# A change to a kernel

A Trainium2 kernel in raw Bass. Each change is traced through the code before it is run; then its result is given, and at the end why.

## The inputs

The reference program's inputs, by name, type and shape:

~~~text
L0_attn_x: float32 [4, 1024, 1024]
L0_attn_Wq: float32 [1024, 1024]
L0_attn_Wv: float32 [1024, 1024]
L0_attn_Wg: float32 [1024, 1024]
L0_attn_Wo: float32 [1024, 1024]
L0_attn_beta: float32 [16]
L0_attn_ln_g: float32 [1024]
L0_attn_ln_b: float32 [1024]
L0_ffn_router_w: float32 [64, 1024]
L0_ffn_w1: float32 [64, 384, 1024]
L0_ffn_v1: float32 [64, 384, 1024]
L0_ffn_w2: float32 [64, 384, 1024]
~~~

## The kernel

This version passes the check below. Parts that the changes do not touch are left out, as marked.

~~~python
from contextlib import ExitStack
import numpy as np
import concourse.bass as bass
from concourse import mybir
F32 = mybir.dt.float32
F32R = mybir.dt.float32r
I32 = mybir.dt.int32
ALU = mybir.AluOpType
ACT = mybir.ActivationFunctionType
AX_X = mybir.AxisListType.X
P = 128
TB = 512
NT = TB // P
# ... lines 14 to 21 left out
def build(nc, x, proj_w, ew, router, lam_in, g_in, b_in, out, batches, seq, experts):
    D = x.shape[1]
    KC = D // P
    FF = ew.shape[3] * 4 // (KC * 2)
    FC = FF // P
    NTOK = batches * seq
    NB = NTOK // TB
    assert seq == 2 * TB and KC == 8 and experts == (NB - 2) * EPB + EARLY + 1 and experts <= SEL
    PW = ew.shape[3]
    PK = KC // 4
    assert PW == PK * 2 * FF == FC * (D // 2)
    XW = D + SEL
    HT = 2 * TB * batches
    NPJ = 4 * KC
    RN = 1.0 / D
    ctx = ExitStack()
    with ctx:
        sem_of = {}
        def sem(name):
            sem_of[name] = ctx.enter_context(nc.semaphore(name))
            return sem_of[name]
        top = [0]
# ... lines 44 to 46 left out
        def place(name, shape, dt, at=None):
            size = int(np.prod(shape[1:])) * 4
            if at is None:
                at = top[0]
                top[0] += size
            assert at + size <= slab_bytes, (name, at, size)
            t = nc.alloc_sbuf_tensor_at(name, shape, dt, offset=slab_at + at, align_bytes=4)
            return t
        ident = place("ident", [P, P], F32)
# ... lines 56 to 68 left out
        half = place("half", [P, 4], F32)
        xT_hi = place("xT_hi", [P, KC, TB], F32R)
        xT_lo = place("xT_lo", [P, KC, TB], F32R)
        at_y = top[0]
        yb = place("yb", [P, KC, TB], F32)
        z_lo = place("z_lo", [P, KC, TB], F32R, at_y)
        at_g = top[0]
        gb = place("gb", [P, KC, TB], F32)
        z_hi = place("z_hi", [P, KC, TB], F32R, at_g)
        pw_raw = place("pw_raw", [P, 2, KC, P], F32)
        pw_hi = place("pw_hi", [P, 2, KC, P], F32R)
        pw_lo = place("pw_lo", [P, 2, KC, P], F32R)
        st = place("st", [P, TB], F32)
        sq = place("sq", [P, TB], F32)
        y_sum = place("y_sum", [P, TB], F32)
        q_sum = place("q_sum", [P, TB], F32)
# ... lines 85 to 92 stand in the diff
        ew_lo = place("ew_lo", [P, 3, PW], F32R)
        xg = place("xg", [P, XW], F32)
        gT_hi = place("gT_hi", [P, KC, P], F32R)
        gT_lo = place("gT_lo", [P, KC, P], F32R)
        sh = place("sh", [P, FF], F32)
        hh = place("hh", [P, FF], F32)
        hT_hi = place("hT_hi", [P, FC, P], F32R)
        hT_lo = place("hT_lo", [P, FC, P], F32R)
        ys = place("ys", [P, D], F32)
        end_e = top[0]
        top[0] = at_e
        at_x = top[0]
        xt = place("xt", [P, 8, D], F32)
        pw2_hi = place("pw2_hi", [P, 2, KC, P], F32R, at_x)
        pw2_lo = place("pw2_lo", [P, 2, KC, P], F32R, at_x + 2 * KC * P * 4)
        rt_hi = place("rt_hi", [P, 2, KC, P], F32R)
# ... lines 109 to 111 left out
        key_iota = place("key_iota", [P, HT // 2], I32, top[0] - HT * 4)
# ... lines 113 to 126 left out
        sm = place("sm", [P, 2, NT], F32)
        nmr = place("nmr", [P, 2, NT], F32)
        top8 = place("top8", [P, 8], F32)
        ln2 = place("ln2", [P, 2, KC], F32)
        ln2_hi = place("ln2_hi", [P, 2, KC], F32R)
        ln6 = place("ln6", [P, KC, P], F32)
        l1 = place("l1", [P, SLOTS], F32)
        l2 = place("l2", [SEL, 2 * SLOTS], F32)
        lf = place("lf", [SEL, SLOTS], F32)
        ka = place("ka", [P, SEL], I32)
        kb = place("kb", [P, SEL], I32)
        kc = place("kc", [P, SEL], I32)
        assert top[0] <= slab_bytes, top[0]
        psX = ctx.enter_context(nc.psum_tensor("psX", [P, 2, TB], F32))
        psH = ctx.enter_context(nc.psum_tensor("psH", [P, 2, TB], F32))
        psY = ctx.enter_context(nc.psum_tensor("psY", [P, 2, TB], F32))
# ... lines 143 to 148 stand in the diff
        s_vconst = sem("s_vconst")
        s_lam = sem("s_lam")
        s_rhi, s_rlo = sem("s_rhi"), sem("s_rlo")
        s_xld = [sem(f"s_xld{u}") for u in range(8)]
        s_xst = [sem(f"s_xst{u}") for u in range(8)]
        s_wst = sem("s_wst")
        s_spare = sem("s_spare")
        s_x0, s_x1 = sem("s_x0"), sem("s_x1")
        s_rw = sem("s_rw")
        s_bn = sem("s_bn")
        s_nm = sem("s_nm")
# ... lines 160 to 165 stand in the diff
        s_shf = sem("s_shf")
        s_ex = sem("s_ex")
        s_tk = sem("s_tk")
        s_wm = sem("s_wm")
        s_mT = sem("s_mT")
        s_key = sem("s_key")
        s_ext = sem("s_ext")
        s_l1 = sem("s_l1")
        s_l2 = sem("s_l2")
        s_mrg = sem("s_mrg")
        s_lf = sem("s_lf")
        s_lfT = sem("s_lfT")
        s_ix = sem("s_ix")
        s_pw = [sem(f"s_pw{u}") for u in range(2)]
        s_pwhi, s_pwlo = sem("s_pwhi"), sem("s_pwlo")
        s_pj = sem("s_pj")
# ... lines 182 to 184 left out
        s_st0 = sem("s_st0")
        s_sq = sem("s_sq")
        s_sum0 = sem("s_sum0")
        s_sum = sem("s_sum")
        s_smm = sem("s_smm")
        s_col = sem("s_col")
        s_rsy = sem("s_rsy")
        s_tT = sem("s_tT")
        s_t6 = sem("s_t6")
        s_ln = sem("s_ln")
        s_lnT = sem("s_lnT")
        s_l6 = sem("s_l6")
        s_sh = sem("s_sh")
        s_t = sem("s_t")
        s_z = sem("s_z")
        s_zhi, s_zlo = sem("s_zhi"), sem("s_zlo")
# ... lines 201 to 207 stand in the diff
        s_ewu = sem("s_ewu")
        s_gi = sem("s_gi")
        s_g = sem("s_g")
        s_w = sem("s_w")
        s_gT = sem("s_gT")
        s_ghi, s_glo = sem("s_ghi"), sem("s_glo")
        s_si = sem("s_si")
        s_hh = sem("s_hh")
        s_hT = sem("s_hT")
        s_hhi, s_hlo = sem("s_hhi"), sem("s_hlo")
        s_ys = sem("s_ys")
        s_sci = sem("s_sci")
        s_sc = sem("s_sc")
        s_passed = sem("s_passed")
        N_PAR = 3
        NTILE = NTOK // P
# ... lines 224 to 239 left out
        def phases(eng, block):
            with eng.Fori(2, NB - 1) as j:
                block(j, first_expert(j), False)
            block(NB - 1, first_expert(NB - 1), True)
        def each_vq(eng, body):
            with eng.Fori(0, KC // 2) as mm:
                body(mm)
        def each_out(eng, last, body):
            if last:
                with eng.Fori(0, KC // 2 - 2) as mm:
                    body(mm, True, True)
                body(KC // 2 - 2, False, True)
                body(KC // 2 - 1, False, False)
            else:
                with eng.Fori(0, KC // 2) as mm:
                    body(mm, True, True)
# ... lines 256 to 261 stand in the diff
            return range(2 * g, 2 * g + 2) if g < 2 else range(NT * (g - 1), NT * g)
        ROUNDS_OUT = (0, 1, 2, 2)
        ROUNDS_VQ = (3, 3, 3, 2)
        MERGE_G = (2, 2, 2, 2, 2, 2, 2, 2)
        def wait_alone(eng, semaphore, value):
            eng.wait_ge(semaphore, value)
            eng.sem_inc(s_passed, 1)
        block = ctx.enter_context(nc.Block())
        @block.sync
        def _(sp):
            def load_x(k):
                sp.dma_start(xt[:, k % 8, :], x[bass.ds(k * P, P), :]).then_inc(s_xld[k % 8], 16)
            def load_proj(j, r, known=False):
                if not known:
                    sp.wait_ge(s_pwlo, NPJ * j + r - 1)
                sp.dma_start(pw_raw[:, r % 2, :, :].rearrange("p k c -> p (k c)"),
                             proj_w[r, :, :]).then_inc(s_pw[r % 2], 16)
            def copy_x(i):
                sp.dma_start(out[bass.ds(i * P, P), :], x[bass.ds(i * P, P), :]
                             ).then_inc(s_x0 if i < NT else s_x1, 16)
            def store_w(q):
                wait_alone(sp, s_wm, q + 1)
                for s in range(NT):
# ... lines 285 to 290 stand in the diff
                                 ).then_inc(s_xst[(k + 1) % 8], 16)
                if 8 <= k + 7 < NTILE:
                    sp.wait_ge(s_xst[(k - 1) % 8], 16 * ((k - 1) // 8 + 1))
                    wait_alone(sp, s_pT, k)
                    load_x(k + 7)
                if k % NT == 0 and k >= 2 * NT:
                    store_w(k // NT - 2)
            def load_piece(e, c, n_prev=None):
# ... lines 299 to 306 stand in the diff
            def load_first(e):
# ... lines 308 to 315 stand in the diff
            load_proj(0, 1, True)
            sp.dma_start(r_raw[:, :, :], router).then_inc(s_rw, 16)
            for k in range(NT, 2 * NT):
                load_x(k)
            sp.dma_start(lam[:, :], lam_in).then_inc(s_par, 16)
            sp.dma_start(ln_g[:, :], g_in).then_inc(s_par, 16)
            sp.dma_start(ln_b[:, :], b_in).then_inc(s_par, 16)
            for k in range(-1, NT):
                router_step(k)
            load_proj(0, 2)
            load_proj(0, 3)
            for p in range(2 * KC):
                load_proj(0, p + 4)
                for k in tiles_under(p):
                    router_step(k)
                if 8 <= p < 8 + NT:
                    copy_x(p - 8)
            for m in range(KC):
# ... lines 334 to 344 stand in the diff
                    store_w(NB - 1)
                next_xn(0, mm)
                for w in range(2):
                    load_proj(0, 3 * KC + 2 * mm + w + 4)
                for i in range(2):
                    copy_x(copied + 2 * mm + i)
            copied += KC
            for mm in range(KC // 2):
                for a in range(2, 6):
                    load_proj(1, 4 * mm + a + 2)
                    copy_x(copied + 5 * mm + a - 2)
                copy_x(copied + 5 * mm + 4)
            assert copied + 5 * KC // 2 == NTILE
            sp.wait_ge(s_l1, SLOTS // 8)
            sp.dma_start(l2[:, SLOTS:2 * SLOTS], l1[SEL:2 * SEL, :]).then_inc(s_l2, 16)
            for m in range(2, KC + 2):
                load_proj(1, 2 * KC + m + 2)
            for mm in range(KC // 2):
# ... lines 363 to 369 stand in the diff
                if mm > 0:
                    load_rest(mm)
                for w in range(2):
                    load_proj(1, 3 * KC + 2 * mm + w + 4)
                if mm == 0:
                    load_rest(0)
                    load_first(1)
                else:
                    load_first(mm + 1)
            def run(j, e0, last):
                def vq(mm):
                    for a in range(2, 6):
                        if a == 4:
                            load_rest(e0 + mm + 1)
                        sp.wait_ge(s_pwlo, n1(j, mm, a) + 1)
                        sp.dma_start(pw_raw[:, a % 2, :, :].rearrange("p k c -> p (k c)"),
                                     proj_w[4 * mm + a + 2, :, :]).then_inc(s_pw[a % 2], 16)
                    load_first(e0 + mm + 2)
                each_vq(sp, vq)
                for m in range(2, KC + 2):
                    sp.wait_ge(s_pwlo, ng(j, m) + 1)
                    sp.dma_start(pw_raw[:, m % 2, :, :].rearrange("p k c -> p (k c)"),
# ... lines 392 to 401 left out
                def outp(mm, loads, splits):
                    if not last:
                        next_xn(j, mm)
                    load_rest(e0 + 7 + mm)
                    for w in range(2, 4):
                        if loads:
                            sp.wait_ge(s_pwlo, n2(j, mm, w) + 1)
                            sp.dma_start(pw_raw[:, w % 2, :, :].rearrange("p k c -> p (k c)"),
# ... lines 410 to 412 left out
                each_out(sp, last, outp)
            phases(sp, run)
        @block.gpsimd
        def _(pool):
            pool.sem_inc(s_sum, 1)
            pool.memset(ident[:, :], 0.0).then_inc(s_const, 1)
            pool.wait_ge(s_const, 1)
            pool.affine_select(out=ident[:, :], in_=ident[:, :], compare_op=ALU.not_equal, fill=1.0, base=0,
# ... lines 421 to 438 left out
            def gather(e):
                pool.tensor_copy(g_idx[:, :], idx[:, bass.ds(e, 1)]).then_inc(s_gi, 1)
                wait_alone(pool, s_gi, e + 1)
                pool.indirect_dma_start(xg[:, :], None, scratch,
                                        bass.IndirectOffsetOnAxis(ap=g_idx[:, 0:1], axis=0)
# ... lines 444 to 448 left out
            def scatter(e, adds):
                wait_alone(pool, s_sc, 16 * (e + 1))
                wait_alone(pool, s_acc, 16 * (adds + 2))
                pool.tensor_copy(s_idx[:, :], idx[:, bass.ds(e, 1)]).then_inc(s_sci, 1)
                pool.wait_ge(s_sci, e + 1)
                wait_alone(pool, s_ys, e + 1)
                pool.indirect_dma_start(out, bass.IndirectOffsetOnAxis(ap=s_idx[:, 0:1], axis=0),
# ... lines 456 to 469 left out
            def z_lo_of(j, m):
                pool.wait_ge(s_zhi, KC * j + m + 1)
                pool.tensor_tensor(z_lo[:, m, :], yb[:, m, :], z_hi[:, m, :].bitcast(F32),
                                   ALU.subtract).then_inc(s_zlo, 1)
            def add_out(j, mm):
                wait_alone(pool, s_go, 16 * j + 8 + 2 * mm + 2 + 2)
                pool.dma_start(out[bass.ds(j * TB, TB), bass.ds(mm * 2 * P, 2 * P)]
                               .rearrange("(t p) c -> p t c", p=P), ot[:, bass.ds((mm % 2) * NT, NT), :],
# ... lines 478 to 494 left out
            for mm in range(KC // 2):
                wait_alone(pool, s_acc, 16 * (mm + 2))
                add_out(0, mm)
            wait_alone(pool, s_smm, 1)
            clear_sums(1)
            for mm in range(KC // 2):
                for h in range(2):
                    add_sums(1, mm, h)
            inv_std_y(1)
            for m in range(KC - 1):
                z_lo_of(1, m)
            pool.wait_ge(s_x1, 16 * (NTILE - NT))
            for mm in range(KC // 2):
                if mm == 0:
                    pool.wait_ge(s_ix, 5)
# ... lines 510 to 516 stand in the diff
                    scatter(mm - 1, KC // 2 + mm)
                    gather_next(mm)
                    wait_alone(pool, s_sc, 16 * (mm + 1))
                add_out(1, mm)
                if mm == 0:
                    gather_next(0)
            def run(j, e0, last):
                wait_alone(pool, s_smm, j)
                clear_sums(j)
                def vq(mm):
                    add_sums(j, mm, 0)
                    scatter(e0 + mm, 4 * j)
                    gather_next(e0 + mm + 1)
                    add_sums(j, mm, 1)
                each_vq(pool, vq)
                inv_std_y(j)
# ... lines 533 to 541 left out
                    if splits:
                        gather_next(e0 + 7 + mm)
                    wait_alone(pool, s_sc, 16 * (e0 + 6 + mm + 2))
                    add_out(j, mm)
                each_out(pool, last, outp)
            phases(pool, run)
            scatter(experts - 1, 4 * NB)
            pool.wait_ge(s_sc, 16 * (experts + 1))
        @block.scalar
        def _(act):
            act.sem_inc(s_go, 2)
            def normalize(k):
                act.wait_ge(s_nm, group_of(k) + 1)
                c = slice(k % NT, k % NT + 1)
                act.activation(xt[:, k % 8, :], xt[:, k % 8, :], ACT.Identity, bias=nmr[:, k // NT % 2, c],
                               scale=rs[:, k // NT % 2, c]).then_inc(s_xn, 1)
# ... lines 558 to 565 stand in the diff
            def logits_lo(q):
                act.wait_ge(s_rt, q + 1)
                act.activation(lg_lo[:, q % 2, :, :], psY[:, q % 2, :].rearrange("p (s e) -> p s e", e=2 * SEL)
                               [:, :, SEL:2 * SEL], ACT.Copy).then_inc(s_lgl, 1)
            def router_step(k):
                if k % NT == 2 and k > NT:
                    exp_of(k // NT - 1)
                turned_hi(k)
                if k + 1 < NTILE:
                    normalize(k + 1)
                if k % NT == 1 and k > NT:
                    logits_lo(k // NT - 1)
            def proj_hi(n, slot, hf, used, dst=pw_hi):
                act.wait_ge(s_pw[slot], 16 * (hf + 1))
                if used is not None:
                    act.wait_ge(s_pj, used)
                act.activation(dst[:, slot, :, :], pw_raw[:, slot, :, :], ACT.Copy).then_inc(s_pwhi, 1)
            def piece_hi(e, c, used=True):
# ... lines 584 to 586 left out
                act.activation(ew_hi[:, c % 3, :], ew_raw[:, c % 3, :], ACT.Copy).then_inc(s_ewhi, 1)
            def silu_h(e):
                act.wait_ge(s_ewu, PIECES * e + 4)
                act.activation(sh[:, :], psH[:, 0, 0:FF], ACT.Silu).then_inc(s_si, 1)
            def hT_hi_of(e):
                act.wait_ge(s_hT, e + 1)
                act.activation(hT_hi[:, :, :].rearrange("p f c -> p (f c)"), psX[:, 0, 0:FF],
                               ACT.Copy).then_inc(s_hhi, 1)
            def y_out(e, part=None):
# ... lines 596 to 598 left out
                for h in range(2) if part is None else (part,):
                    wait_alone(act, s_ewu, PIECES * e + 5 + h)
                    o = act.activation(ys[:, h * TB:(h + 1) * TB], psY[:, h, :], ACT.Copy,
                                       scale=w_tab[:, bass.ds(e, 1)])
                if part != 0:
                    o.then_inc(s_ys, 1)
            def gT_hi_of(e):
                wait_alone(act, s_g, 16 * (e + 1))
                act.activation(w_tab[:, bass.ds(e, 1)], xg[:, bass.ds(e + D, 1)], ACT.Copy).then_inc(s_w, 1)
                act.wait_ge(s_gT, e + 1)
                act.activation(gT_hi[:, :, :], chunks(psX), ACT.Copy).then_inc(s_ghi, 1)
# ... lines 610 to 620 left out
            def rows6(j):
                act.wait_ge(s_tT, j + 1)
                act.activation(tok6T[:, :], psH[:, 1, :], ACT.Copy).then_inc(s_t6, 1)
            def z_hi_of(j, m):
                act.wait_ge(s_z, KC * j + m + 1)
                act.activation(z_hi[:, m, :], yb[:, m, :], ACT.Copy).then_inc(s_zhi, 1)
            def out_copy(j, mm, w):
# ... lines 628 to 630 left out
                for t in (2 * w, 2 * w + 1):
                    o = act.activation(ot[:, bass.ds((mm % 2) * NT + t, 1), :].rearrange("p a c -> p (a c)"), psA[:, w, (t % 2) * 2 * P:(t % 2 + 1) * 2 * P], ACT.Copy,
# ... lines 633 to 646 left out
            act.activation(r_hl[:, :, 0:SEL], r_raw[:, :, :], ACT.Copy).then_inc(s_rhi, 1)
# ... lines 648 to 660 left out
            act.wait_ge(s_lnT, 1)
            act.activation(ln6T[:, :, :], chunks(psH), ACT.Copy).then_inc(s_l6, 1)
            for m in range(KC):
                proj_next(0, 2 * KC + m + 2)
                gate(0, m)
                if m == 1:
                    rows6(0)
                router_step(NTILE - KC + m)
                if m == 2:
                    z_hi_of(0, 0)
                if m >= 2:
                    z_hi_of(0, m - 1)
            z_hi_of(0, KC - 1)
            def out_weights(mm):
                for w in range(2):
                    r = 3 * KC + 2 * mm + w
# ... lines 677 to 686 stand in the diff
                    logits_lo(NB - 1)
                take_xT(0, mm)
                out_copy(0, mm, 0)
                if mm == 0:
                    exp_of(NB - 1)
                out_copy(0, mm, 1)
            for mm in range(KC // 2):
                proj_next(1, 4 * mm + 2)
                proj_next(1, 4 * mm + 3)
                square(1, mm, 0)
                proj_next(1, 4 * mm + 4)
                proj_next(1, 4 * mm + 5)
                square(1, mm, 1)
            for m in range(KC):
                proj_next(1, 2 * KC + m + 2)
                gate(1, m)
# ... lines 703 to 734 left out
            def run_out(j, e, mm, splits, last):
                hT_hi_of(e)
                if not last:
# ... lines 738 to 753 left out
            def run(j, e0, last):
                def vq(mm):
                    e = e0 + mm
                    S = lambda a: proj_hi(None, a % 2, half1(j, mm, a), n1(j, mm, a) - 1)
# ... lines 758 to 816 left out
                each_out(act, last, lambda mm, loads, splits: run_out(j, e0 + 6 + mm, mm, splits, last))
# ... lines 818 to 821 left out
        def _(dve):
            dve.sem_inc(s_vq, 2)
            dve.memset(half[:, :], -0.5).then_inc(s_vconst, 1)
            def stats_tile(k):
                dve.wait_ge(s_xld[k % 8], 16 * (k // 8 + 1))
                for i in range(2):
                    o = dve.bn_stats(bn[:, k // NT % 2, k % NT, i, :], xt[:, k % 8, i * TB:(i + 1) * TB])
                if k == tiles_of(group_of(k))[-1]:
                    o.then_inc(s_bn, 1)
            def stats_of(g):
                wait_alone(dve, s_bn, 3 * g + 1)
                h, c = tiles_of(g)[0] // NT % 2, slice(tiles_of(g)[0] % NT, tiles_of(g)[-1] % NT + 1)
                for k in tiles_of(g):
                    o = dve.bn_aggr(mv[:, h, k % NT, :], bn[:, h, k % NT, :, :].rearrange("p a b -> p (a b)"))
                o.then_inc(s_bn, 1)
                dve.wait_ge(s_bn, 3 * g + 2)
                dve.tensor_scalar(ve[:, h, c], mv[:, h, c, 1], EPS, None, ALU.add).then_inc(s_bn, 1)
            def shift_of(g):
                dve.wait_ge(s_rs, g + 1)
                h, c = tiles_of(g)[0] // NT % 2, slice(tiles_of(g)[0] % NT, tiles_of(g)[-1] % NT + 1)
                dve.scalar_tensor_tensor(nmr[:, h, c], mv[:, h, c, 0], -1.0, rs[:, h, c], ALU.mult,
                                         ALU.mult).then_inc(s_nm, 1)
            def low(k):
                dve.wait_ge(s_phi, k + 1)
                c = slice(k * P, (k + 1) * P)
                dst, hi = (xT_lo[:, :, c], xT_hi[:, :, c]) if k < NT else (rt_lo[:, k % 2, :, :],
                                                                         rt_hi[:, k % 2, :, :])
                ps = psX if k % 2 == 0 or k >= NTILE - KC else psH
                dve.tensor_tensor(dst, chunks(ps), hi.bitcast(F32), ALU.subtract).then_inc(s_plo, 1)
            def take_logits(q):
                dve.wait_ge(s_lgl, q + 1)
                dve.tensor_tensor(lg[:, :, :], psY[:, q % 2, :].rearrange("p (s e) -> p s e", e=2 * SEL)
                                  [:, :, 0:SEL], lg_lo[:, q % 2, :, :], ALU.add).then_inc(s_tk, 1)
            def top8_of(q):
                E = experts
                own = lambda i: dve.wait_ge(s_tk, TKS * q + i)
                own(1)
                for s in range(NT):
                    o = dve.max(m8[:, s, :], lg[:, s, 0:E])
                o.then_inc(s_tk, 1)
                own(2)
                dve.tensor_tensor(shf[:, :, :], lg[:, :, :], m8[:, :, 0:1].to_broadcast([P, NT, SEL]),
                                  ALU.subtract).then_inc(s_shf, 1)
                for s in range(NT):
                    o = dve.match_replace(rep[:, s, 0:E], m8[:, s, :], lg[:, s, 0:E], NEG)
                o.then_inc(s_tk, 1)
                own(3)
                dve.tensor_scalar(mk[:, :, q % 2 * SEL:q % 2 * SEL + E], rep[:, :, 0:E], NEG, None,
# ... lines 870 to 892 left out
            def router_step(k):
                if k % NT == NT - 1 and k + 1 < NTILE:
                    shift_of(group_of(k + 1))
                low(k)
                if k + 5 < NTILE:
                    stats_tile(k + 5)
                if k % NT == 2 and k + 2 < NTILE:
# ... lines 900 to 907 left out
            def find8(src, into, n, steps, copied):
                dve.max(top8[0:src.shape[0], :], src).then_inc(steps, 1)
                dve.wait_ge(steps, 2 * n + 1)
                dve.tensor_copy(into[:, bass.ds(n * 8, 8)], top8[0:src.shape[0], :]).then_inc(copied, 1)
# ... lines 912 to 914 left out
            def proj_lo(n, slot, dst=(pw_hi, pw_lo)):
                dve.wait_ge(s_pwhi, n + 1)
                dve.tensor_tensor(dst[1][:, slot, :, :], pw_raw[:, slot, :, :], dst[0][:, slot, :, :].bitcast(F32),
                                  ALU.subtract).then_inc(s_pwlo, 1)
            def piece_lo(e, c):
                dve.wait_ge(s_ewhi, PIECES * e + c + 1)
                dve.tensor_tensor(ew_lo[:, c % 3, :], ew_raw[:, c % 3, :], ew_hi[:, c % 3, :].bitcast(F32),
                                  ALU.subtract).then_inc(s_ewlo, 1)
            def hidden(e):
                dve.wait_ge(s_si, e + 1)
                dve.tensor_tensor(hh[:, :], psH[:, 1, 0:FF], sh[:, :], ALU.mult).then_inc(s_hh, 1)
# ... lines 926 to 929 left out
            def hT_lo_of(e):
                dve.wait_ge(s_hhi, e + 1)
                dve.tensor_tensor(hT_lo[:, :, :].rearrange("p f c -> p (f c)"), psX[:, 0, 0:FF],
                                  hT_hi[:, :, :].rearrange("p f c -> p (f c)").bitcast(F32),
                                  ALU.subtract).then_inc(s_hlo, 1)
            def gT_lo_of(e):
                dve.wait_ge(s_ghi, e + 1)
                dve.tensor_tensor(gT_lo[:, :, :], chunks(psX), gT_hi[:, :, :].bitcast(F32),
                                  ALU.subtract).then_inc(s_glo, 1)
            def scan(j, mm, h):
# ... lines 940 to 942 left out
                dve.tensor_tensor_scan(st[:, :], lam[:, bass.ds(m, 1)].to_broadcast([P, TB]), psA[:, 0, :],
                                       start[:, bass.ds(m, 1)], ALU.mult, ALU.add).then_inc(s_vq, 1)
            def times_q(j, mm, h):
# ... lines 946 to 949 left out
                dve.tensor_copy(carry[:, bass.ds(m, 1)], st[:, TB - 1:TB]).then_inc(s_car, 1)
            def shift_in(j, m):
                dve.wait_ge(s_sh, KC * j + m + 1)
                ps = psH if isinstance(j, int) and j == 0 else psY
                dve.scalar_tensor_tensor(yb[:, m, :], yb[:, m, :], ln_g[:, m:m + 1], ps[:, m % 2, :],
# ... lines 955 to 959 left out
            def token_var(j):
                own = lambda i: dve.wait_ge(s_col, CS * j + i)
                dve.wait_ge(s_smm, j + 1)
                dve.tensor_scalar(col[:, 0:2, :], psH[:, 0, 0:2 * NT].rearrange("p (i t) -> p i t", t=NT),
# ... lines 964 to 967 left out
                dve.tensor_tensor(col[:, 2, :], col[:, 1, :], col[:, 2, :], ALU.subtract).then_inc(s_col, 1)
                own(3)
                dve.tensor_scalar(col[:, 3, :], col[:, 2, :], 0.0, EPS, ALU.max, ALU.add).then_inc(s_col, 1)
            def token_six(j):
# ... lines 972 to 975 left out
                dve.tensor_copy(col_hi[:, :, :], col[:, 0:2, :]).then_inc(s_col, 1)
                own(6)
                six = tok6[:, :, 0:6].rearrange("p t (i r) -> p i t r", r=3)
                hi = col_hi[:, :, :].bitcast(F32)
                for r in range(2):
                    dve.tensor_copy(six[:, :, :, r], hi)
                dve.tensor_tensor(six[:, :, :, 2], col[:, 0:2, :], hi, ALU.subtract).then_inc(s_col, 1)
            def lo_z7(j):
                dve.wait_ge(s_zhi, KC * (j + 1))
                dve.tensor_tensor(z_lo[:, KC - 1, :], yb[:, KC - 1, :], z_hi[:, KC - 1, :].bitcast(F32),
                                  ALU.subtract).then_inc(s_zlo7, 1)
            def starts(j):
                dve.wait_ge(s_car, KC * j + 1)
                dve.tensor_scalar(start[:, :], carry[:, :], keep[:, bass.ds(j, 1)], None,
                                  ALU.mult).then_inc(s_st0, 1)
                wait_alone(dve, s_st0, j + 1)
# ... lines 992 to 998 stand in the diff
            stats_of(0)
            stats_tile(2)
            shift_of(0)
            stats_tile(3)
            stats_of(1)
            dve.memset(carry[:, :], 0.0).then_inc(s_car, 1)
            dve.memset(idx[:, :], 0)
            dve.memset(ones[:, :], 1.0)
            shift_of(1)
            for b in range(NB):
                dve.memset(keep[:, b:b + 1], float(b % 2))
            dve.memset(wt[:, :, :, :], 0.0)
            dve.memset(tok6[:, :, :], 0.0)
            low(0)
            stats_tile(4)
# ... lines 1014 to 1019 left out
            dve.tensor_tensor(r_hl[:, :, SEL:2 * SEL], r_raw[:, :, :], r_hl[:, :, 0:SEL].bitcast(F32),
                              ALU.subtract).then_inc(s_rlo, 1)
# ... lines 1022 to 1037 left out
            hi = ln2_hi[:, :, :].bitcast(F32)
            for r in (0, 2):
                dve.tensor_copy(six[:, :, :, r], hi)
            dve.tensor_tensor(six[:, :, :, 1], ln2[:, :, :], hi, ALU.subtract).then_inc(s_ln, 1)
# ... lines 1042 to 1056 left out
            for m in range(KC):
# ... lines 1058 to 1072 left out
                router_step(NTILE - KC + m)
# ... lines 1074 to 1143 left out
            dve.tensor_scalar(ka[:, :], psX[:, 0, 0:SEL], -1.0, float(2 * HT), ALU.mult,
# ... lines 1145 to 1170 left out
            def run_out(j, e, mm, splits, last):
                hT_lo_of(e)
                if not last:
# ... lines 1174 to 1184 left out
            def run(j, e0, last):
                starts(j)
                def vq(mm):
                    e = e0 + mm
                    S = lambda a: proj_lo(n1(j, mm, a), a % 2)
# ... lines 1190 to 1242 left out
                gate_in(j, 7)
                piece_lo(e + 2, 3)
                lo_z7(j)
                piece_lo(e + 2, 4)
                piece_lo(e + 2, 5)
                hidden(e + 2)
                each_out(dve, last, lambda mm, loads, splits: run_out(j, e0 + 6 + mm, mm, splits, last))
            phases(dve, run)
            hT_lo_of(experts - 1)
        @block.tensor
        def _(pe):
            def three(dst, l_hi, l_lo, r_hi_, r_lo_, first, last):
                pe.matmul(dst, l_hi, r_hi_, start=first, stop=False)
                pe.matmul(dst, l_hi, r_lo_, start=False, stop=False)
                return pe.matmul(dst, l_lo, r_hi_, start=False, stop=last)
            pe.wait_ge(s_const, 2)
            def turn_tile(k):
# ... lines 1260 to 1267 stand in the diff
                                     xt[:, k % 8, c * P:(c + 1) * P], ident[:, :])
                o.then_inc(s_pT, 1)
            def logits(k):
                q, s = k // NT, k % NT
                pe.wait_ge(s_plo, k + 1)
                if k == 0:
                    pe.wait_ge(s_rlo, 1)
                if s == 0 and q >= 2:
                    pe.wait_ge(s_tk, TKS * (q - 2) + 1)
                    if q % 2 == 1:
                        pe.wait_ge(s_key, q // 2)
                for c in range(KC):
                    for i in range(2):
                        t = (xT_hi, xT_lo)[i][:, c, k * P:(k + 1) * P] if k < NT else (rt_hi, rt_lo)[i][:, k % 2, c, :]
                        o = pe.matmul(psY[:, q % 2, s * 2 * SEL:(s + 1) * 2 * SEL], t, r_hl[:, c, :],
                                      start=c == 0 and i == 0, stop=c == KC - 1 and i == 1)
                if s == NT - 1:
                    o.then_inc(s_rt, 1)
            def masks_turn(b):
                pe.wait_ge(s_tk, TKS * (2 * b + 1) + 4)
                for s in range(NT):
                    o = pe.transpose(psY[:, 1, s * P:(s + 1) * P], mk[:, s, :], ident[:, :])
                o.then_inc(s_mT, 1)
            def router_step(k):
                if k < NTILE:
# ... lines 1293 to 1296 left out
            def proj(n, bank, slot, hi, lo):
                pe.wait_ge(s_pwlo, n + 1)
                for k in range(KC):
                    o = three(psA[:, bank, :], pw_hi[:, slot, k, :], pw_lo[:, slot, k, :], hi[:, k, :],
                              lo[:, k, :], k == 0, k == KC - 1)
                o.then_inc(s_pj, 1)
            def vq_proj(j, mm, a):
# ... lines 1304 to 1306 left out
                proj(n1(j, mm, a), a % 2, a % 2, xT_hi, xT_lo)
            def g_proj(j, m):
# ... lines 1309 to 1312 left out
                proj(ng(j, m), m % 2, m % 2, xT_hi, xT_lo)
# ... lines 1314 to 1331 left out
            def gather_turn(e):
                pe.wait_ge(s_g, 16 * (e + 1))
                for k in range(KC):
                    o = pe.transpose(psX[:, k // 4, (k % 4) * P:(k % 4 + 1) * P], xg[:, k * P:(k + 1) * P],
                                     ident[:, :])
                o.then_inc(s_gT, 1)
            def hidden_mm(e, parts=range(4)):
                for c in parts:
# ... lines 1340 to 1342 left out
                    for kk in range(PK):
                        k = PK * c + kk
                        for w in range(2):
                            cols = slice((2 * kk + w) * FF, (2 * kk + w + 1) * FF)
                            o = three(psH[:, w, 0:FF], gT_hi[:, k, :], gT_lo[:, k, :], ew_hi[:, c % 3, cols],
                                      ew_lo[:, c % 3, cols], k == 0, k == KC - 1)
                    o.then_inc(s_ewu, 1)
            def hidden_turn(e):
                pe.wait_ge(s_hh, e + 1)
                for f in range(FC):
                    o = pe.transpose(psX[:, 0, f * P:(f + 1) * P], hh[:, f * P:(f + 1) * P], ident[:, :])
                o.then_inc(s_hT, 1)
            def output_mm(e, halves=range(2)):
                for h in halves:
# ... lines 1357 to 1360 left out
                    for f in range(FC):
                        cols = slice(f * TB, (f + 1) * TB)
                        o = three(psY[:, h, :], hT_hi[:, f, :], hT_lo[:, f, :], ew_hi[:, c % 3, cols],
                                  ew_lo[:, c % 3, cols], f == 0, f == FC - 1)
                    o.then_inc(s_ewu, 1)
            def token_sums(j):
                pe.wait_ge(s_sum, KC * (j + 1) + 1)
                for i, t in enumerate((y_sum, q_sum)):
                    for s in range(NT):
                        o = pe.matmul(psH[:, 0, i * NT + s:i * NT + s + 1], t[:, s * P:(s + 1) * P],
                                      ones[:, 0:1], start=True, stop=True)
                o.then_inc(s_smm, 1)
            def token_turn(j):
                pe.wait_ge(s_col, CS * j + 7)
                for t in range(NT):
                    o = pe.transpose(psH[:, 1, t * P:(t + 1) * P], tok6[:, t, :], ident[:, :])
                o.then_inc(s_tT, 1)
            def shift(j, m):
                if m > 1:
                    pe.wait_ge(s_t, KC * j + m - 1)
# ... lines 1381 to 1392 stand in the diff
            logits(0)
            turn_tile(3)
            logits(1)
            logits(2)
            pe.wait_ge(s_plo, NT)
            for p in range(2 * KC):
                vq_proj(0, p // 4, p % 4)
                for k in tiles_under(p):
                    router_step(k)
            pe.wait_ge(s_ln, 3)
            pe.wait_ge(s_plo, NTILE - KC)
            for k in range(KC):
                o = pe.transpose(psH[:, k // 4, (k % 4) * P:(k % 4 + 1) * P], ln6[:, k, :], ident[:, :])
            o.then_inc(s_lnT, 1)
            for m in range(KC):
                g_proj(0, m)
                if m == 0:
                    pe.wait_ge(s_l6, 1)
                    token_sums(0)
                elif m == 1:
                    token_turn(0)
                elif m == 2:
                    pe.wait_ge(s_t6, 1)
                    shift(0, 0)
                    shift(0, 1)
                else:
                    shift(0, m - 1)
                router_step(NTILE - KC + m)
            shift(0, KC - 1)
            router_step(NTILE)
            for mm in range(KC // 2):
                if mm == 1:
# ... lines 1425 to 1433 stand in the diff
                for a in range(4):
                    vq_proj(1, mm, a)
            for m in range(KC):
                g_proj(1, m)
                if m == 0:
                    token_sums(1)
                elif m == 1:
                    token_turn(1)
                elif m == 2:
                    pe.wait_ge(s_t6, 2)
                    shift(1, 0)
                    shift(1, 1)
                else:
                    shift(1, m - 1)
            shift(1, KC - 1)
            out_proj(1, 0, 0, (0,))
# ... lines 1450 to 1463 stand in the diff
            out_proj(1, 1, 1, (1,))
            output_mm(0)
            gather_turn(1)
            hidden_mm(1)
# ... lines 1468 to 1475 stand in the diff
                out_proj(j, mm, 1, (1,))
                hidden_mm(e + 1)
            run_out(1, 1, 2, False)
            run_out(1, 2, 3, False)
            def run(j, e0, last):
                wait_alone(pe, s_xlo, 4 * j)
                def vq(mm):
                    e = e0 + mm
                    vq_proj(j, mm, 0)
                    vq_proj(j, mm, 1)
                    hidden_turn(e)
                    vq_proj(j, mm, 2)
                    output_mm(e)
                    gather_turn(e + 1)
                    vq_proj(j, mm, 3)
                    hidden_mm(e + 1)
# ... lines 1492 to 1522 left out
                each_out(pe, last, lambda mm, loads, splits: run_out(j, e0 + 6 + mm, mm, last))
# ... lines 1524 to 1526 left out
def kernel(L0_attn_x, L0_attn_Wq, L0_attn_Wv, L0_attn_Wg, L0_attn_Wo, L0_attn_beta, L0_attn_ln_g,
# ... lines 1528 to 1530 left out
    B, S, D = L0_attn_x.shape
    E, F, _ = L0_ffn_w1.shape
    K, H = D // P, L0_attn_beta.shape[0]
    NB = B * S // TB
# ... lines 1535 to 1540 left out
    down = np.asarray(L0_ffn_w2).reshape(E, F // P, P, 2, D // 2).transpose(0, 3, 2, 1, 4).reshape(E, 2, P, -1)
# ... lines 1542 to 1545 left out
    beta = np.ascontiguousarray(np.repeat(np.asarray(L0_attn_beta), D // H).reshape(K, P).T)
    arrays = {
        "x": np.ascontiguousarray(np.asarray(L0_attn_x).reshape(B * S, D)), "proj_w": steps, "ew": ew,
# ... lines 1549 to 1551 left out
    aps = {n: nc.dram_tensor(n + "_dram", a.shape, F32, kind="ExternalInput").ap() for n, a in arrays.items()}
    out = nc.dram_tensor("out_dram", (B * S, D), F32, kind="ExternalOutput").ap()
# ... lines 1554 to 1556 left out
    return r.results[0]["out_dram"].reshape(B, S, D)
~~~

## The check

Each version is built for the chip and then run in the instruction-level simulator with its race detector on. The run must end, and the outputs must be finite and agree with the reference within bounds. A version can fail by a data race, a semaphore race, a deadlock, NaN or inf, wrong values, a read of memory that it has not written, or a refusal by the build. The simulator fills memory that was never written with NaN and refuses most reads of bytes that still belong to an earlier tile.

## Change 1, to the kernel above

~~~diff
--- before.py
+++ after.py
@@ -85,8 +85,10 @@
         tok6 = place("tok6", [P, NT, P], F32)
         tok6T = place("tok6T", [P, TB], F32R)
         ln6T = place("ln6T", [P, KC, P], F32R)
-        xn = place("xn", [P, D], F32)
+        xn = place("xn", [P, KC, P], F32)
+        at_o = top[0]
         ot = place("ot", [P, 2 * NT, 2 * P], F32)
+        xraw = place("xraw", [P, 2, KC, P], F32, at_o)
         at_e = top[0]
         ew_raw = place("ew_raw", [P, 3, PW], F32)
         ew_hi = place("ew_hi", [P, 3, PW], F32R)
@@ -143,6 +145,7 @@
         psA = ctx.enter_context(nc.psum_tensor("psA", [P, 2, TB], F32))
         chunks = lambda ps: ps[:, :, :].rearrange("p a (b c) -> p (a b) c", c=P)
         scratch = nc.dram_tensor("xn_scratch", (NTOK + P, XW), F32).ap()
+        turned = nc.dram_tensor("xn_turned", (NTOK // P + 1, P, D), F32).ap()
         unused = nc.dram_tensor("unused", (2, P, 4), F32).ap()
         s_par = sem("s_par")
         s_const = sem("s_const")
@@ -160,6 +163,8 @@
         s_rs = sem("s_rs")
         s_xn = sem("s_xn")
         s_pT = sem("s_pT")
+        s_praw = sem("s_praw")
+        s_tst = [sem(f"s_tst{u}") for u in range(2)]
         s_phi, s_plo = sem("s_phi"), sem("s_plo")
         s_rt = sem("s_rt")
         s_lgl = sem("s_lgl")
@@ -201,7 +206,6 @@
         s_zlo7 = sem("s_zlo7")
         s_acc = sem("s_acc")
         s_xnl = sem("s_xnl")
-        s_xT = sem("s_xT")
         s_xhi, s_xlo = sem("s_xhi"), sem("s_xlo")
         s_ew = [sem(f"s_ew{u}") for u in range(3)]
         s_ewhi, s_ewlo = sem("s_ewhi"), sem("s_ewlo")
@@ -256,6 +260,8 @@
         def tiles_under(p):
             per = (0, 1, 2, 3, 5)
             return range(4 + 5 * (p // 4) + per[p % 4], 4 + 5 * (p // 4) + per[p % 4 + 1])
+        def bank_of(k):
+            return psX if k % 2 == 0 or k >= NTILE - KC else psH
         def group_of(k):
             return k // 2 if k < NT else k // NT + 1
         def tiles_of(g):
@@ -285,6 +291,10 @@
                     sp.dma_start(scratch[bass.ds((NT * q + s) * P, P), D:XW],
                                  wt[:, q % 2, s, :]).then_inc(s_wst, 16)
             def router_step(k):
+                if k > NT:
+                    wait_alone(sp, s_praw, k - NT)
+                    sp.dma_start(turned[k - 1, :, :], xraw[:, (k - 1) % 2, :, :].rearrange("p k c -> p (k c)")
+                                 ).then_inc(s_tst[(k - 1) % 2], 16)
                 if k + 1 < NTILE:
                     wait_alone(sp, s_xn, k + 2)
                     sp.dma_start(scratch[bass.ds((k + 1) * P, P), 0:D], xt[:, (k + 1) % 8, :]
@@ -299,8 +309,9 @@
                 if n_prev is not None:
                     sp.wait_ge(s_ewlo, n_prev)
                 sp.dma_start(ew_raw[:, c % 3, :], ew[e, c, :, :]).then_inc(s_ew[c % 3], 16)
-            def load_xn(row):
-                sp.dma_start(xn[:, :], scratch[bass.ds(row, P), 0:D]).then_inc(s_xnl, 16)
+            def load_xn(tile):
+                sp.dma_start(xn[:, :, :].rearrange("p k c -> p (k c)"),
+                             turned[bass.ds(tile, 1), :, :].rearrange("a p c -> p (a c)")).then_inc(s_xnl, 16)
             def load_rest(e, cs=range(3)):
                 for c in cs:
                     load_piece(e, 3 + c, PIECES * e + 1 + c)
@@ -308,8 +319,8 @@
                 for c in range(3):
                     load_piece(e, c, PIECES * e - 2 + c)
             def next_xn(j, mm):
-                sp.wait_ge(s_xT, 4 * j + mm + 1)
-                load_xn((j + 1) * TB + (mm + 1) * P)
+                sp.wait_ge(s_xlo, 4 * j + mm + 1)
+                load_xn((j + 1) * NT + mm + 1)
             for k in range(NT):
                 load_x(k)
             load_proj(0, 0, True)
@@ -334,11 +345,14 @@
                 load_proj(0, 2 * KC + m + 4)
                 router_step(NTILE - KC + m)
             router_step(NTILE)
+            sp.dma_start(turned[NTILE, :, :], xt[:, 7, :]).then_inc(s_spare, 16)
             sp.dma_start(scratch[NTOK:NTOK + P, 0:D], xt[:, 7, :]).then_inc(s_spare, 16)
             sp.dma_start(scratch[NTOK:NTOK + P, D:XW], wt[:, 0, 0, :]).then_inc(s_spare, 16)
             for u in range(8):
                 sp.wait_ge(s_xst[u], 16 * (NTILE // 8))
-            load_xn(TB)
+            for u in range(2):
+                sp.wait_ge(s_tst[u], 16 * (NTILE - NT) // 2)
+            load_xn(NT)
             copied = NT
             for mm in range(KC // 2):
                 if mm == 1:
@@ -363,7 +377,7 @@
                 if mm == 0:
                     sp.wait_ge(s_ix, 5)
                     sp.wait_ge(s_wst, 16 * NTILE)
-                    sp.wait_ge(s_spare, 32)
+                    sp.wait_ge(s_spare, 48)
                     for c in range(3):
                         load_piece(0, c)
                 next_xn(1, mm)
@@ -510,7 +524,7 @@
                     pool.wait_ge(s_wst, 16 * NTILE)
                     for u in range(8):
                         pool.wait_ge(s_xst[u], 16 * (NTILE // 8))
-                    pool.wait_ge(s_spare, 32)
+                    pool.wait_ge(s_spare, 48)
                     gather(0)
                     wait_alone(pool, s_acc, 16 * (KC // 2 + 2))
                 else:
@@ -558,8 +572,11 @@
             def turned_hi(k):
                 act.wait_ge(s_pT, k + 1)
                 dst = xT_hi[:, :, k * P:(k + 1) * P] if k < NT else rt_hi[:, k % 2, :, :]
-                ps = psX if k % 2 == 0 or k >= NTILE - KC else psH
-                act.activation(dst, chunks(ps), ACT.Copy).then_inc(s_phi, 1)
+                act.activation(dst, chunks(bank_of(k)), ACT.Copy).then_inc(s_phi, 1)
+                if k >= NT:
+                    if k >= NT + 2:
+                        wait_alone(act, s_tst[k % 2], 16 * ((k - NT) // 2))
+                    act.activation(xraw[:, k % 2, :, :], chunks(bank_of(k)), ACT.Copy).then_inc(s_praw, 1)
             def exp_of(q):
                 act.wait_ge(s_shf, q + 1)
                 act.activation(ex[:, :, :], shf[:, :, :], ACT.Exp).then_inc(s_ex, 1)
@@ -677,10 +694,12 @@
                     proj_hi(None, w, r // 2, None if mm == 1 else n2(0, mm - 2, 1) + 1,
                             pw2_hi if mm % 2 else pw_hi)
             def take_xT(j, mm):
-                act.wait_ge(s_xT, 4 * j + mm + 1)
-                act.activation(xT_hi[:, :, bass.ds(mm * P, P)], chunks(psH), ACT.Copy).then_inc(s_xhi, 1)
+                act.wait_ge(s_xnl, 16 * (4 * j + mm + 1))
+                act.activation(xT_hi[:, :, bass.ds(mm * P, P)], xn[:, :, :], ACT.Copy).then_inc(s_xhi, 1)
             for u in range(4):
                 act.wait_ge(s_xst[u], 16 * (NTILE // 8))
+            for u in range(2):
+                act.wait_ge(s_tst[u], 16 * (NTILE - NT) // 2)
             for mm in range(KC // 2):
                 out_weights(mm + 1)
                 if mm == 0:
@@ -992,7 +1011,7 @@
             def xT_lo_of(j, mm):
                 dve.wait_ge(s_xhi, 4 * j + mm + 1)
                 c = bass.ds(mm * P, P)
-                dve.tensor_tensor(xT_lo[:, :, c], chunks(psH), xT_hi[:, :, c].bitcast(F32),
+                dve.tensor_tensor(xT_lo[:, :, c], xn[:, :, :], xT_hi[:, :, c].bitcast(F32),
                                   ALU.subtract).then_inc(s_xlo, 1)
             stats_tile(0)
             stats_tile(1)
@@ -1260,8 +1279,11 @@
                 pe.wait_ge(s_xn, k + 1)
                 if k >= NTILE - KC:
                     pe.wait_ge(s_plo, k)
+                    pe.wait_ge(s_praw, k - NT)
                 elif k >= 2:
                     pe.wait_ge(s_plo, k - 1)
+                    if k >= NT + 2:
+                        pe.wait_ge(s_praw, k - 1 - NT)
                 ps = psX if k % 2 == 0 or k >= NTILE - KC else psH
                 for c in range(KC):
                     o = pe.transpose(ps[:, c // 4, (c % 4) * P:(c % 4 + 1) * P],
@@ -1381,12 +1403,6 @@
                 ps = psH if isinstance(j, int) and j == 0 else psY
                 pe.matmul(ps[:, m % 2, :], ln6T[:, m, :], tok6T[:, :], start=True, stop=True
                           ).then_inc(s_sh, 1)
-            def xn_turn(j, mm):
-                pe.wait_ge(s_xnl, 16 * (4 * j + mm + 1))
-                for k in range(KC):
-                    o = pe.transpose(psH[:, k // 4, (k % 4) * P:(k % 4 + 1) * P],
-                                     xn[:, k * P:(k + 1) * P], ident[:, :])
-                o.then_inc(s_xT, 1)
             turn_tile(0)
             turn_tile(1)
             turn_tile(2)
@@ -1425,9 +1441,6 @@
                     masks_turn(NB // 2 - 1)
                 weights = (pw2_hi, pw2_lo) if mm % 2 else (pw_hi, pw_lo)
                 out_proj(0, mm, 0, weights=weights)
-                if mm > 0:
-                    pe.wait_ge(s_xlo, mm)
-                xn_turn(0, mm)
                 out_proj(0, mm, 1, weights=weights)
             wait_alone(pe, s_xlo, 4)
             for mm in range(KC // 2):
@@ -1450,14 +1463,10 @@
             pe.wait_ge(s_lf, 1 + SLOTS // 8)
             pe.transpose(psX[:, 0, 0:SEL], lf[:, :], ident[0:SEL, 0:SEL]).then_inc(s_lfT, 1)
             out_proj(1, 0, 0, (1,))
-            xn_turn(1, 0)
             out_proj(1, 0, 1)
             pe.wait_ge(s_ix, 5)
             gather_turn(0)
-            pe.wait_ge(s_xlo, 5)
-            xn_turn(1, 1)
             out_proj(1, 1, 0)
-            pe.wait_ge(s_xlo, 6)
             hidden_mm(0)
             out_proj(1, 1, 1, (0,))
             hidden_turn(0)
@@ -1468,8 +1477,6 @@
             def run_out(j, e, mm, last):
                 out_proj(j, mm, 0)
                 hidden_turn(e)
-                if not last:
-                    xn_turn(j, mm)
                 out_proj(j, mm, 1, (0,))
                 output_mm(e)
                 gather_turn(e + 1)
~~~

### Trace

1. The diff, hunk by hunk:
   - `xn` becomes `[P, KC, P]`; new `xraw [P, 2, KC, P]` lies at `at_o`, over `ot`.
   - New DRAM `turned`, NTILE+1 tiles of `[P, D]`.
   - New `s_praw`, `s_tst[2]`; `s_xT` goes.
   - `bank_of(k)` names the transpose banks.
   - SP `router_step` stores `xraw` to `turned[k-1]`.
   - `load_xn` and `next_xn` use tile numbers and wait on `s_xlo`.
   - A spare store joins; spare waits become 48, and SP waits for `s_tst`.
   - ACT `turned_hi` makes a second PSUM copy; `take_xT` reads `xn`; ACT waits for both `s_tst` before output.
   - DVE `xT_lo_of` reads `xn`.
   - PE `turn_tile` waits for `s_praw`; `xn_turn` and its calls go, with waits on `s_xlo` at mm, 5 and 6.

2. Space and aliasing. `xn` stays 1024 words per partition. `xraw` is 2*8*128 = 2048 words and `ot` is 2*4*256 = 2048, so no bytes are added. Could `ot` be written while a store still reads `xraw`? ACT writes `ot` in `out_copy`, after `act.wait_ge(s_tst[u], 16 * (NTILE - NT) // 2)` for both slots. Each parity gets exactly (NTILE-4)/2 stores, so all are complete. That alias closes.

3. Counts for `xraw`. Tile 4 writes slot 0 and makes `s_praw` 1. SP at k=5 waits for 1 and stores `turned[4]` from slot (5-1)%2 = 0. Tile 5 uses slot 1. Tile 6 waits `s_tst[0]` ≥ 16*(2//2) = 16, which only tile 4's full completion gives. A middle tile, 12, waits for 64: stores 4, 6, 8 and 10. The last, NTILE-1, is stored in SP `router_step(NTILE)`. Two stores on one `s_tst` cannot be in flight together, because the later needs an `s_praw` increment behind ACT's wait for the earlier. The Trainium skill's DMA page warns about intermediate counts; here every wait has its full earlier total.

4. Does the circular flow deadlock? ACT for tile k waits for store k-2, issued in SP `router_step(k-1)`. That step waits `s_praw` for tile k-2 and `s_xn` for tile k, both produced by ACT in its step k-1 or earlier. With two tiles under one projection, as 7 and 8 at p=3, SP passes `load_proj(0, 7)` first, needing `s_pwlo` 6. The surrounding ACT and DVE lines there are omitted. DVE's `low(8)` can still run, since `s_phi` is raised before ACT's possible stop on `s_tst`. In the last KC tiles, `proj_next(0, 2 * KC + m + 2)` precedes ACT's `router_step`, which feeds SP's matching load. No printed cycle appears.

5. PE overwriting of the transpose banks. Tile 6 waits `s_plo` 5 and `s_praw` 1, covering both readers of tile 4 in psX. Tile 7 waits 2, covering tile 5 in psH. For k ≥ NTILE-KC all transposes use psX; `s_praw >= k - NT` covers tile k-1 and `s_plo >= k` covers DVE. Tile NTILE-KC also has older bank users covered. No PE write overtakes the added read.

6. Can the added ACT read meet DVE on the same bank? The first activation increments `s_phi`, then the second reads `chunks(bank_of(k))`. DVE waits only for `s_phi`, then reads `chunks(ps)` in `low(k)`. At tile 4 both can read psX concurrently, and nothing orders these reads. The Trainium skill's PSUM page says simultaneous ScalarE and VectorE reads of one bank × quadrant collide. This is a real chip exposure. It is not a read-write data race: neither access changes bytes, and the printed check does not state that its detector models two-read bank timing. The suspicion remains open for the forecast.

7. Who writes `turned` before it is read? SP stores tiles 4 to NTILE-1 and waits both complete totals before `load_xn(NT)`. Tile NTILE comes from finite `xt[:, 7, :]`. SP waits `s_spare` 48 before block 1's later loads, while the first read of tile NTILE is at the final non-last phase. The expert buffers over `xt` are also loaded after 48. Pool has the matching 48.

8. `xn` counts: the initial load gives 16 for tile 4. `next_xn(0,0)` waits `s_xlo` 1 and loads 5; `next_xn(0,3)` waits 4 and loads 8, giving 80. `take_xT(1,0)` waits 16*5 = 80. The final prefetch is NTILE, inside NTILE+1. ACT reads, raises `s_xhi`, DVE reads and raises `s_xlo`, and only then does SP overwrite `xn`. Both readers are covered.

9. Removing `xn_turn` removes PE as a gate on `xT_hi` writes. Could block 0's g projection still read it? ACT runs `gate(0,7)` first, whose wait is omitted. Independently, the first `xn` load needs all `s_tst`, hence tile NTILE-1's transpose. PE issues `router_step(NTILE-1)` after `g_proj(0,7)`, and the Trainium skill's TensorE page gives MATMUL completion in order. Later blocks run the gates before output, with the exact waits omitted. PE still waits `s_xlo` 4 before block 1 and `4 * j` at later phases.

10. The removed `s_xlo` 5 and 6 waits guarded psH turns that no longer exist. SP now waits for `s_xlo` before `load_rest`. In phases, ACT and DVE `run_out` begin with `hT_hi_of(e)` / `hT_lo_of(e)` and then the non-last branch, so they do not first need expert e+1's rest. In block 1, pieces 0 to 2 of expert 0 are issued before `next_xn(1,0)`. No printed ring is found; the omitted bodies decide the exact positions.

11. Values and operands: PSUM holds features × chunk × token, and the DRAM round trip keeps that order. Storing fp32 in `xraw` keeps the low part that `xT_lo` needs. The load's size-one dimension `a` joins `c` without changing the byte order. DMA touches only SBUF and DRAM, never PSUM.

12. The riskiest new access is ACT's second transpose-bank read beside `low(k)`. For data ordering, PE's `s_praw` and `s_plo` waits close its overwrite. The unordered two-read bank timing is the main reservation; if the check treats it as a collision, B comes first. On balance a narrow pass is forecast, since byte hazards, counts and values close on the printed lines.

Verdict before the run: it passes the check (chance of passing: 56 in 100).

### Result

The version failed with a data race.

~~~text
PsumBankConflict: PSUM bank conflict (core 0): DVE READ(psX) and the earlier Activation READ(psX) both use PSUM bank 0, partitions 0-31, and nothing orders them: the earlier instruction is Activation instruction #16 and engine DVE is only synchronized with Activation instructions through #15.
Prior Instruction I-2209 : ACT Activation out=[dt.float32@xraw_82_set:[[2048, 128], [1, 1024]]] in=[dt.float32@psX_set:[[1024, 128], [1, 1024]], 0, 1, 0] func=ActivationFunctionType.Copy  update:S[s_praw]++1
Current Instruction I-4253 : DVE TensorTensor wait:S[s_phi]>=5 out=[dt.float32r@rt_lo_98_set:[[2048, 128], [1, 1024]]] in=[dt.float32@psX_set:[[1024, 128], [1, 1024]], dt.float32@rt_hi_97_set:[[2048, 128], [1, 1024]]] op=AluOpType.subtract  update:S[s_plo]++1
~~~

## Trying a fix

Step 6 found this fault: ACT's `s_praw` copy (Activation #16) and `low(4)`, released by `s_phi` 5 (through #15), both read psX bank 0. Step 5 missed its relative: the `ln6` transposes into psH wait only for `s_plo`, not for the copy of tile NTILE-KC-1. Both need an order.

~~~diff
--- before.py
+++ after.py
@@ -577,4 +577,5 @@
                     if k >= NT + 2:
                         wait_alone(act, s_tst[k % 2], 16 * ((k - NT) // 2))
+                    act.wait_ge(s_plo, k + 1)
                     act.activation(xraw[:, k % 2, :, :], chunks(bank_of(k)), ACT.Copy).then_inc(s_praw, 1)
             def exp_of(q):
@@ -1418,4 +1419,5 @@
             pe.wait_ge(s_ln, 3)
             pe.wait_ge(s_plo, NTILE - KC)
+            pe.wait_ge(s_praw, NTILE - KC - NT)
             for k in range(KC):
                 o = pe.transpose(psH[:, k // 4, (k % 4) * P:(k % 4 + 1) * P], ln6[:, k, :], ident[:, :])
~~~

ACT's copy of tile k now follows `low(k)`, and PE turns `ln6` into psH only after the last odd-bank copy. `low(k)` needs only `s_phi`, raised before the new wait, so the pair forms no ring by itself. The risk is a left-out DVE line before `low(k)` that needs a later ACT line, or the older hold on `s_tst`; mirrored orders make that unlikely. No space changes. Chance of passing: 77 in 100.

The patched version passed the check.

The run confirms that the two added waits pass together; the patched version was not run on a chip. The `s_plo` wait cures the reported pair and gives up the overlap of `low(k)` with the `xraw` copy, which either order would cost. No run reported the `ln6` conflict or tested its wait alone. The try left out that the `ln6` transposes also wait for `s_ln` 3; no printed line ties that count to the copy, but some of the DVE lines around it are left out. That no ring forms was partly a guess at left-out DVE lines, which the pass bears out for this check.

## Why change 1 failed

The deciding rule is stated by the message and the PSUM page that step 6 cites: two engines on one bank × quadrant need ordering, reads included. Before the change the sole ACT read of a tile raised `s_phi`, so DVE's wait covered it, and `s_plo` covered both readers for any later PE write, the `ln6` transposes included.

A chip would be exposed too: that page measured overlapping ScalarE and VectorE reads raising `PSUM_COLLISION`, mostly with wrong data. This kernel was not run on a chip.

The trace in hindsight. Step 6 found the exact pair at tile 4, wrote "nothing orders these reads" and left the suspicion open; its statements hold. The error lay in the weight given to the pair: the forecast leaned on "It is not a read-write data race: neither access changes bytes", as if the checker counted only accesses that change bytes. The PSUM page cited in step 6 makes read against read a collision, and that was not used to decide.

Step 12 made this error by resting a pass on byte hazards, counts and values, although the one suspicion left open was enough to fail.

Step 5 holds for the waits in `turn_tile`, but its "No PE write overtakes the added read" is too wide: the `ln6` transposes also write psH, and neither of their printed waits, on `s_ln` and `s_plo`, counts the added copy. The patched version adds `s_praw` there. For the same reason step 12 is too wide where it says that PE's waits "close its overwrite" and that byte hazards close on the printed lines. The counts in steps 3, 4 and 8 recount correctly.

To carry over. When a change adds a second PSUM read after the instruction that signals another engine, check that the added read is ordered, before or after, against each other engine's use of that bank and quadrant, since ScalarE and VectorE reads there conflict even though neither writes, and that a later PE write there waits for the added read.
